# A change to a kernel

A Trainium2 kernel in raw Bass for eight cores. Each change is traced through the code before it is run; then its result is given, and at the end why.

## The inputs

The reference program's inputs, by name, type and shape, before any split over the cores:

~~~text
L0_attn_a_x: float32 [2, 2048, 256]
L0_attn_a_wq: float32 [256, 48]
L0_attn_a_wk: float32 [256, 48]
L0_attn_a_wv: float32 [256, 256]
L0_attn_a_wo: float32 [256, 256]
L0_attn_a_head_dirs: float32 [16, 3]
L0_attn_a_scale: float32 [1]
L0_attn_b_w_qkv: float32 [768, 256]
L0_attn_b_b_qkv: float32 [768]
L0_attn_b_w_out: float32 [256, 256]
L0_attn_b_b_out: float32 [256]
L0_ffn_router_w: float32 [256, 8]
L0_ffn_router_b: float32 [8]
L0_ffn_expert_w: float32 [8, 256, 256]
L0_ffn_expert_b: float32 [8, 256]
~~~

## The kernel

This version passes the check below. Parts that the changes do not touch are left out, as marked.

~~~python
from contextlib import ExitStack
import numpy as np
import concourse.bass as bass
from concourse import mybir
F32 = mybir.dt.float32
BF16 = mybir.dt.bfloat16
ALU = mybir.AluOpType
ACT = mybir.ActivationFunctionType
AX = mybir.AxisListType.X
ds = bass.ds
P = 128
N_CORES = 8
B, T, C, H = 2, 2048, 256, 16
HD = C // H
KC = C // P
NT = T // P
CH = 4
NCH = NT // CH
CW = CH * P
# ... lines 20 to 23 left out
CHUNK_STEPS = 3
# ... lines 25 to 38 left out
PAIRS = NT // 2
# ... lines 40 to 42 left out
class Linked:
    def __init__(self, eng, sem, base=0):
        self.eng, self.sem, self.base, self.n = eng, sem, base, 0
    def __call__(self, ins):
        self.n += 1
        ins.then_inc(self.sem, 1)
        self.eng.wait_ge(self.sem, self.base + self.n)
def hybrid_kernel(nc, io):
    with ExitStack() as whole:
        def sb(name, shape, dt=F32, ctx=whole):
            return ctx.enter_context(nc.sbuf_tensor(name, shape, dt))
        def ps(name, shape, dt=F32, ctx=whole):
            return ctx.enter_context(nc.psum_tensor(name, shape, dt))
        VO = sb("VO", [P, H, NT, HD])
        STATS = sb("STATS", [P, 2, NT])
        MEAN, RS = STATS[:, 0, :], STATS[:, 1, :]
        identf = sb("identf", [P, P])
        X = sb("X", [P, NT, C])
        own_out = X[:, CH:CH + OWN_TILES, :]
        parts_a = {s: nc.dram_tensor(f"parts_a_{s}", [H, len(A_TERMS), A_D, T], BF16).ap() for s in "qk"}
        parts_b = {s: nc.dram_tensor(f"parts_b_{s}", [H, 3, HD, T], BF16).ap() for s in "qk"}
# ... lines 64 to 78 left out
        def normalise_tile(out, tile):
            return nc.vector.tensor_scalar(out, X[:, ds(tile, 1), :].rearrange("p a n -> p (a n)"),
                                           MEAN[:, ds(tile, 1)], RS[:, ds(tile, 1)], ALU.subtract, ALU.mult)
        def rstd_stage(name):
            with ExitStack() as ctx:
                rooted = ctx.enter_context(nc.semaphore(name + "_rooted"))
# ... lines 85 to 92 left out
        def load_stage():
            with ExitStack() as ctx:
                st = stats_scratch("ld", ctx)
                x_in = [ctx.enter_context(nc.semaphore(f"x_in{c}")) for c in range(NCH)]
                consts_in = ctx.enter_context(nc.semaphore("consts_in"))
                steps = ctx.enter_context(nc.semaphore("ld_steps"))
                with nc.Block() as block:
                    @block.sync
                    def _(sp):
                        for c in range(NCH):
                            sp.dma_start(X[:, c * CH:(c + 1) * CH, :],
                                         io["x"][c * CW:(c + 1) * CW].rearrange("(t p) c -> p t c", p=P)).then_inc(x_in[c], 16)
                        sp.dma_start(identf[:], io["ident"]).then_inc(consts_in, 16)
# ... lines 106 to 111 left out
        def project_a_stage():
            with ExitStack() as ctx:
                def sem(name):
                    return ctx.enter_context(nc.semaphore("pa_" + name))
# ... lines 116 to 119 left out
                xn = sb("pa_xn", [P, CH, C], ctx=ctx)
                xnT = [sb(f"pa_xnT{i}", [P, KC, CW], ctx=ctx) for i in range(2)]
                qk3 = sb("pa_qk3", [112, CW], ctx=ctx)
                z = sb("pa_z", [P, CW], ctx=ctx)
                rest = sb("pa_rest", [P, CW], ctx=ctx)
                part = [sb(f"pa_part{i}", [P, CW], BF16, ctx=ctx) for i in range(3)]
                psT = ps("pa_psT", [P, KC, CW], ctx=ctx)
                psV = ps("pa_psV", [P, CH, C], ctx=ctx)
                psQ = ps("pa_psQ", [P, CW], ctx=ctx)
                psZ = ps("pa_psZ", [P, CW], ctx=ctx)
                weights_in, normed, transposed, xnT_ready = sem("weights_in"), sem("normed"), sem("transposed"), sem("xnT_ready")
                v_ready, v_taken, q_ready, q_taken = sem("v_ready"), sem("v_taken"), sem("q_ready"), sem("q_taken")
                z_ready, z_taken, split, stored = sem("z_ready"), sem("z_taken"), sem("split"), sem("stored")
                with nc.Block() as block:
                    @block.sync
                    def _(sp):
# ... lines 136 to 140 left out
                        for c in range(0, NCH):
                            sp.wait_ge(split, c * 3 + 3)
                            for s, half in (("q", 0), ("k", 1)):
                                for j, terms in enumerate(A_TERMS):
                                    src = part[terms[half]][64 * half:64 * half + 64, :]
                                    dst = parts_a[s][0:H, j, :, ds(c * CW, CW)]
                                    sp.dma_start(dst, src).then_inc(stored, 16)
                        sp.wait_ge(stored, NCH * n_store * 16)
                    @block.vector
                    def _(dve):
                        def normalise(n):
                            dve.wait_ge(transposed, n)
                            for t in range(CH):
                                normalise_tile(xn[:, t, :], n * CH + t).then_inc(normed, 1)
                        normalise(0)
                        for n in range(NCH):
# ... lines 157 to 160 left out
                            dve.wait_ge(v_ready, n + 1)
                            for t in range(CH):
                                dst = VO[:, :, n * CH + t, :]
                                nc.vector.tensor_copy(dst, psV[:, t, :].rearrange("p (h d) -> p h d", h=H)).then_inc(v_taken, 1)
                            dve.wait_ge(z_taken, n * 3 + 2)
                            nc.vector.tensor_tensor(rest[:], z[:], part[0][:], ALU.subtract).then_inc(split, 1)
                            dve.wait_ge(z_taken, n * 3 + 3)
                            nc.vector.tensor_tensor(part[2][:], rest[:], part[1][:], ALU.subtract).then_inc(split, 2)
                    @block.scalar
                    def _(act):
                        def copy_turned(n, par):
                            act.wait_ge(transposed, n + 1)
                            nc.scalar.activation(xnT[par][:], psT[:], ACT.Copy).then_inc(xnT_ready, 1)
                        act.wait_ge(weights_in, 64)
                        copy_turned(0, 0)
                        for n in range(NCH):
                            if n + 1 < NCH:
                                act.wait_ge(v_ready, n)
                                copy_turned(n + 1, (n + 1) % 2)
                            act.wait_ge(z_ready, n + 1)
                            act.wait_ge(stored, n * (2 * len(A_TERMS) * 16))
                            nc.scalar.activation(z[:], psZ[:], ACT.Copy, scale=qscale[:]).then_inc(z_taken, 1)
                            act.wait_ge(z_taken, n * 3 + 1)
                            nc.scalar.activation(part[0][:], z[:], ACT.Copy).then_inc(z_taken, 1)
                            act.wait_ge(split, n * 3 + 1)
                            nc.scalar.activation(part[1][:], rest[:], ACT.Copy).then_inc(z_taken, 1)
                    @block.tensor
                    def _(pe):
                        def turn(n):
                            pe.wait_ge(xnT_ready, n)
                            for t in range(CH):
                                pe.wait_ge(normed, n * CH + (t + 1))
                                for k in range(KC):
                                    last = nc.tensor.transpose(psT[:, k, t * P:(t + 1) * P], xn[:, t, k * P:(k + 1) * P], identf[:])
                            last.then_inc(transposed, 1)
                        pe.wait_ge(weights_in, 64)
                        turn(0)
                        for n in range(NCH):
                            tokens = xnT[n % 2]
                            pe.wait_ge(xnT_ready, n + 1)
# ... lines 201 to 209 left out
                            pe.wait_ge(v_taken, n * CH)
# ... lines 211 to 214 left out
                            last.then_inc(v_ready, 1)
# ... lines 216 to 224 left out
        def attention_a_stage():
# ... lines 226 to 231 left out
            with ExitStack() as ctx:
                def sem(name):
                    return ctx.enter_context(nc.semaphore("aa_" + name))
# ... lines 235 to 254 left out
                psT = ps("aa_psT", [P, CH, P], ctx=ctx)
# ... lines 256 to 267 left out
                summed, max_steps, clear_steps = sem("summed"), sem("max_steps"), sem("clear_steps")
# ... lines 269 to 276 left out
                with nc.Block() as block:
                    @block.sync
                    def _(sp):
                        sp.wait_ge(cleared, 1)
                        sp.dma_start(upper[:, BANK - P:], io["masks"][0]).then_inc(masks_in, 16)
                        def load(head, q, k, row, done):
                            for side, dst in (("q", q), ("k", k)):
                                src = parts_a[side][ds(head, 1)].rearrange("a e r t -> (a e r) t")
                                sp.dma_start(dst[row:row + A_ROWS, :], src).then_inc(done, 16)
# ... lines 286 to 311 left out
                    def _(dve):
                        link = Linked(dve, clear_steps)
# ... lines 314 to 326 left out
                        nc.vector.tensor_copy(identb[:], identf[:]).then_inc(consts, 1)
                        dve.wait_ge(masks_in, 16)
                        def normalise(head):
                            dve.wait_ge(u_turned, head + 1)
                            nc.vector.reciprocal(rsum[:], u_view[:, :, :, HD]).then_inc(summed, 1)
                            dve.wait_ge(summed, head + 1)
                            nc.vector.tensor_tensor(head_out(head), u_view[:, :, :, 0:HD],
                                                    rsum[:].unsqueeze(3).broadcast_to([P, CH, CH, HD]),
                                                    ALU.mult).then_inc(normalised, 1)
# ... lines 336 to 364 left out
                    def _(pool):
# ... lines 366 to 373 left out
                        def copy_values(head, par):
                            src = VO[:, ds(head, 1), :, :].rearrange("p a t d -> p (a t) d")
                            nc.gpsimd.tensor_copy(vst[par][:, :, 0:HD], src).then_inc(v_copied, 1)
                        def split_max(head):
                            pool.wait_ge(max_steps, head * max_links + max_links)
                            pool.wait_ge(m_turned, head)
                            high, mid, low = (mparts[:, i * NT:(i + 1) * NT] for i in range(3))
# ... lines 381 to 401 left out
                    def _(act):
                        def copy_acc(head):
                            act.wait_ge(pv_done, head * NT + NT)
                            act.wait_ge(u_turned, head)
                            nc.scalar.activation(u[:], acc[:], ACT.Copy).then_inc(acc_copied, 1)
                        def copy_max_row(head):
                            act.wait_ge(m_turned, head + 1)
                            act.wait_ge(m_in, head * 16)
                            nc.scalar.activation(mrow[:], psM[0:3 * NT, :], ACT.Copy).then_inc(m_row, 1)
# ... lines 411 to 426 left out
                    def _(pe):
# ... lines 428 to 499 left out
                        pe.wait_ge(normalised, H - 1)
                        turn_out(H - 1)
        def out_project_stage(name, w_name, b_name, load_next, n_chunks):
            with ExitStack() as ctx:
                def sem(n):
                    return ctx.enter_context(nc.semaphore(f"{name}_{n}"))
                by_head = n_chunks == NCH
                w = sb(f"{name}_w", [P, KC, C], ctx=ctx)
                bias = sb(f"{name}_bias", [P, C], ctx=ctx)
# ... lines 509 to 511 left out
                psT = [ps(f"{name}_psT{i}", [P, KC, CW], ctx=ctx) for i in range(2)]
                psY = [ps(f"{name}_psY{i}", [P, CH, C], ctx=ctx) for i in range(2)]
                w_in, by_token, turned, oT_ready = sem("w_in"), sem("by_token"), sem("turned"), sem("oT_ready")
                y_ready, added, stat_steps = sem("y_ready"), sem("added"), sem("stat_steps")
                n_in = 16 + (16 if b_name else 0)
                with nc.Block() as block:
                    @block.sync
                    def _(sp):
                        sp.dma_start(w[:], io[w_name].rearrange("(k p) n -> p k n", p=P)).then_inc(w_in, 16)
                        if b_name:
                            sp.dma_start(bias[:], io[b_name]).then_inc(w_in, 16)
                        load_next(sp)
                    if by_head:
                        @block.scalar
                        def _(act):
                            for c in range(n_chunks):
                                if c >= 2:
                                    act.wait_ge(turned, c - 1)
# ... lines 530 to 534 left out
                    def _(pe):
                        def front(c):
# ... lines 537 to 544 left out
                            last.then_inc(turned, 1)
                        def back(c):
# ... lines 547 to 555 left out
                        pe.wait_ge(w_in, n_in)
# ... lines 557 to 562 left out
                    def _(dve):
                        def front(c):
# ... lines 565 to 567 left out
                            dve.wait_ge(turned, c + 1)
                            nc.vector.tensor_copy(oT[par][:], psT[par][:]).then_inc(oT_ready, 1)
                        def back(c):
                            link = Linked(dve, stat_steps, c * (CHUNK_STEPS + (1 if b_name else 0)))
# ... lines 572 to 575 left out
                            nc.vector.tensor_tensor(x_chunk, psY[c % 2][:], x_chunk, ALU.add).then_inc(added, 1)
                            dve.wait_ge(added, c + 1)
                            chunk_stats(link, c, st)
                        dve.wait_ge(w_in, n_in)
# ... lines 580 to 584 left out
        def ffn_weights(name, ctx):
# ... lines 586 to 590 left out
            w_in = ctx.enter_context(nc.semaphore(f"{name}_w_in"))
            def load(sp):
                for k in range(KC):
                    sp.dma_start(ew[:, k, :, :], io["expert_w"][:, k * P:(k + 1) * P, :].rearrange("e p d -> p e d")).then_inc(w_in, 16)
                sp.dma_start(eb[:], io["expert_b"]).then_inc(w_in, 16)
                sp.dma_start(rw[:], io["router_w"].rearrange("(k p) n -> p k n", p=P)).then_inc(w_in, 16)
                sp.dma_start(rb[:], io["router_b"]).then_inc(w_in, 16)
                sp.dma_start(countdown[:], io["countdown"]).then_inc(w_in, 16)
            return (ew, eb, rw, rb, countdown, w_in), load
        def ffn_stage(name, weights, n_chunks, stats_after):
            ew, eb, rw, rb, countdown, w_in = weights
            HALF = NE // 2
            with ExitStack() as ctx:
                def sem(n):
                    return ctx.enter_context(nc.semaphore(f"{name}_{n}"))
                xn = sb(f"{name}_xn", [P, CH, C], ctx=ctx)
                xnT = [sb(f"{name}_xnT{i}", [P, KC, CW], ctx=ctx) for i in range(2)]
# ... lines 608 to 615 left out
                psT = ps(f"{name}_psT", [P, KC, CW], ctx=ctx)
# ... lines 617 to 620 left out
                normed, turned, xnT_ready = sem("normed"), sem("turned"), sem("xnT_ready")
# ... lines 622 to 633 left out
                with nc.Block() as block:
                    @block.scalar
                    def _(act):
                        def copy_turned(n, par):
                            act.wait_ge(turned, n + 1)
                            nc.scalar.activation(xnT[par][:], psT[:], ACT.Copy).then_inc(xnT_ready, 1)
                        def chunk(n, par, more):
# ... lines 641 to 643 left out
                            nc.scalar.activation(gateT[:], psG, ACT.Copy).then_inc(gateT_ready, 1)
# ... lines 645 to 650 left out
                    def _(pe):
                        pe.wait_ge(w_in, 96)
                        def turn(n):
                            for t in range(CH):
                                pe.wait_ge(normed, n * CH + (t + 1))
                                for k in range(KC):
                                    last = nc.tensor.transpose(psT[:, k, t * P:(t + 1) * P], xn[:, t, k * P:(k + 1) * P], identf[:])
                            last.then_inc(turned, 1)
                        def expert_unit(n, par, u):
# ... lines 660 to 662 left out
                            for pair in range(0, HALF, 2):
                                for k in range(KC):
                                    e = half * HALF + pair
                                    last = nc.tensor.matmul(psE[u % 2][:, pair:pair + 2, :], xnT[par][:, k, t * P:(t + 1) * P],
                                                            ew[:, k, e:e + 2, :], start=(k == 0), stop=(k == KC - 1))
                            last.then_inc(e_ready, 1)
                        def chunk(n, par, more):
                            pe.wait_ge(xnT_ready, n + 1)
                            for t in range(CH):
                                for k in range(KC):
                                    last = nc.tensor.matmul(psL[:, t, :], xnT[par][:, k, t * P:(t + 1) * P], rw[:, k, :],
                                                            start=(k == 0), stop=(k == KC - 1))
# ... lines 675 to 678 left out
                            for t in range(CH):
                                last = nc.tensor.transpose(psG[:, t, :], gate[:, t, :], identf[:])
# ... lines 681 to 686 left out
                            for u in range(3, units):
                                if u == 5 and more:
                                    turn(n + 1)
                                expert_unit(n, par, u)
                        turn(0)
# ... lines 692 to 694 left out
                    def _(dve):
                        dve.wait_ge(w_in, 96)
                        def normalise(n):
                            dve.wait_ge(turned, n)
                            for t in range(CH):
                                normalise_tile(xn[:, t, :], n * CH + t).then_inc(normed, 1)
                        def route(n):
                            link = Linked(dve, router_steps, n * router_links)
                            dve.wait_ge(logits_ready, n + 1)
                            link(nc.vector.tensor_tensor(logit[:], psL, over_tokens(rb[:]), ALU.add))
                            link(nc.vector.tensor_reduce(top[:], logit[:], AX, ALU.max))
                            nc.vector.tensor_tensor(logit[:], logit[:], over_experts(top[:]), ALU.subtract).then_inc(shifted, 1)
                            dve.wait_ge(exped, n + 1)
                            link(nc.vector.tensor_reduce(total[:], prob[:], AX, ALU.add))
                            link(nc.vector.reciprocal(total[:], total[:]))
                            link(nc.vector.tensor_tensor(prob[:], prob[:], over_experts(total[:]), ALU.mult))
                            link(nc.vector.tensor_reduce(top[:], prob[:], AX, ALU.max))
                            link(nc.vector.tensor_tensor(hit[:], prob[:], over_experts(top[:]), ALU.is_equal))
                            link(nc.vector.tensor_tensor(hit[:], hit[:], over_tokens(countdown[:]), ALU.mult))
                            link(nc.vector.tensor_reduce(top[:], hit[:], AX, ALU.max))
                            link(nc.vector.tensor_tensor(hit[:], hit[:], over_experts(top[:]), ALU.is_equal))
                            nc.vector.tensor_tensor(gate[:], hit[:], prob[:], ALU.mult).then_inc(gated, 1)
                            dve.wait_ge(gated, n + 1)
                        def chunk(n, more):
                            route(n)
                            link = Linked(dve, x_steps, n * x_links)
                            for u in range(units):
                                t, half = u // 2, u % 2
                                if u == 2:
                                    dve.wait_ge(bias_ready, n + 1)
                                    x_chunk = X[:, ds(n * CH, CH), :]
                                    link(nc.vector.tensor_tensor(x_chunk, psB[:], x_chunk, ALU.add))
                                dve.wait_ge(e_ready, n * units + (u + 1))
                                x_tile = X[:, ds(n * CH + t, 1), :].rearrange("p a n -> p (a n)")
                                for e in range(HALF):
                                    g = half * HALF + e
                                    link(nc.vector.scalar_tensor_tensor(x_tile, psE[u % 2][:, e, :], gate[:, t, g:g + 1],
                                                                        x_tile, ALU.mult, ALU.add))
                                if u == 3 and more:
                                    normalise(n + 1)
                            if stats_after:
                                chunk_stats(link, n, st)
                        normalise(0)
                        for n in range(n_chunks):
                            chunk(n, n + 1 < n_chunks)
        def project_b_stage():
            with ExitStack() as ctx:
                def sem(name):
                    return ctx.enter_context(nc.semaphore("pb_" + name))
# ... lines 744 to 751 stand in the diff
                rest = sb("pb_rest", [P, HB, CW], ctx=ctx)
# ... lines 753 to 769 stand in the diff
                        sp.dma_start(w[:], io["w_qkv"].rearrange("(k p) n -> p k n", p=P)).then_inc(w_in, 16)
# ... lines 771 to 884 stand in the diff
            n_units = NT * per_tile
            q_runs = [(0, 3), (1, 2), (2, 1)]
            k_runs = [3, 2, 1]
            K1 = HD * sum(terms for _, terms in q_runs)
            K2 = K1 + 1
            bank_parts = [(tile, c) for tile in BY_PE for c in range(0, T, BANK)]
            runs = [tiles for p in range(PAIRS) for tiles in [[i for i in (2 * p, 2 * p + 1) if i not in BY_PE]] if tiles]
            run_of = {i: r for r, tiles in enumerate(runs) for i in tiles}
            run_after = {p: [r for r, tiles in enumerate(runs) if tiles[0] // 2 == p] for p in range(PAIRS)}
            n_runs, n_bank_parts = len(runs), len(bank_parts)
            beside_clips, pair_cols = 3 * T // 2, 2 * T
            early = [(k * beside_clips, (k + 1) * beside_clips) for k in range(PAIRS)]
            by_pool = (NT - 1) * T
            squares = early + [(c, min(c + pair_cols, by_pool)) for c in range(PAIRS * beside_clips, by_pool, pair_cols)]
            squares_of = [next(k + 1 for k, (_, c1) in enumerate(squares) if c1 >= min((p + 1) * pair_cols, by_pool)) for p in range(PAIRS)]
            with ExitStack() as ctx:
                def sem(name):
                    return ctx.enter_context(nc.semaphore("ab_" + name))
                f = sb("ab_f", [P, NT, T], ctx=ctx)
                spare = [X[:, NT // 2 + CH * i:NT // 2 + CH * (i + 1), :].rearrange("p t c -> p (t c)").bitcast(BF16) for i in range(2)]
                qs = [sb("ab_qs", [P, T], BF16, ctx=ctx)[:], spare[0]]
                ks = [sb("ab_ks", [P, T], BF16, ctx=ctx)[:], spare[1]]
                neg = sb("ab_neg", [P, NT, T], mybir.dt.uint8, ctx=ctx)
                two = sb("ab_two", [P, P], mybir.dt.uint8, ctx=ctx)
                minus_one = sb("ab_minus_one", [P, P], BF16, ctx=ctx)
                per_right = sb("ab_per_right", [P, P], ctx=ctx)
                vst = sb("ab_vst", [P, NT, 32], ctx=ctx)
                u = sb("ab_u", [P, P], ctx=ctx)
                least = sb("ab_least", [P, OWN_TILES], ctx=ctx)
                rsum = sb("ab_rsum", [P, OWN_TILES], ctx=ctx)
                ncol = sb("ab_ncol", [P, NT], ctx=ctx)
                psC = ps("ab_psC", [P, RING, BANK], ctx=ctx)
                psX = [ps(f"ab_psX{i}", [P, BANK], ctx=ctx) for i in range(2)]
                sums = ps("ab_sums", [P, 4, P], ctx=ctx)
                acc, psT = sums[:, 0, :], sums[:, 1, :]
                rcol = sums[:, 2, 0:NT]
                u_view = psT.rearrange("p (j e) -> p j e", j=OWN_TILES)
                two8 = two[:].bitcast(mybir.dt.float8e4)
                neg8 = neg[:].bitcast(mybir.dt.float8e4)
                cleared, stacks_in = sem("cleared"), [sem("stacks_in0"), sem("stacks_in1")]
                c_ready, c_taken = sem("c_ready"), sem("c_taken")
                neg_ready = sem("neg_ready")
                squared, self_squared = sem("squared"), sem("self_squared")
                rooted, arctaned = sem("rooted"), sem("arctaned")
# ... lines 929 to 945 left out
                with nc.Block() as block:
                    @block.sync
                    def _(sp):
                        def load(head):
                            row = 0
                            for part, terms in q_runs:
                                src = parts_b["q"][head:head + 1, part].broadcast_to([terms, HD, T])
                                sp.dma_start(qs[head % 2][row:row + terms * HD, :], src).then_inc(stacks_in[head % 2], 16)
                                row += terms * HD
                            row = 0
                            for terms in k_runs:
                                src = parts_b["k"][head:head + 1, 0:terms].rearrange("a e d t -> (a e d) t")
                                sp.dma_start(ks[head % 2][row:row + terms * HD, :], src).then_inc(stacks_in[head % 2], 16)
                                row += terms * HD
# ... lines 960 to 966 left out
                    def _(pe):
                        def unit(head, kind, n):
# ... lines 969 to 971 left out
                            for a in range(2):
                                back = 3 - a
                                out = psC[:, bank_of(this, a), :]
                                if this >= back:
                                    pe.wait_ge(c_taken, this - back + 1)
# ... lines 977 to 1012 left out
                        for h in range(H):
# ... lines 1014 to 1032 left out
                            nc.tensor.transpose(psT, u[:], identf[:]).then_inc(u_turned, 1)
                    @block.vector
                    def _(dve):
# ... lines 1036 to 1044 left out
                        nc.vector.tensor_scalar(two[:], identf[:], TWO8, None, ALU.mult).then_inc(cleared, 1)
# ... lines 1046 to 1057 left out
                        def tangents(head, p):
                            dve.wait_ge(rooted, head * PAIRS + p + 1)
# ... lines 1060 to 1064 left out
                        def half_angles(head, run):
# ... lines 1066 to 1068 left out
                            nc.vector.scalar_tensor_tensor(tiles, neg[:, first:last + 1, :], float(np.pi) / 2 / ONE8, tiles,
                                                           ALU.mult, ALU.subtract).then_inc(halved, 1)
                        def scale_values(head, p):
                            tiles = slice(2 * p, 2 * p + 2)
                            link = Linked(dve, scale_steps, (head * PAIRS + p) * scale_links)
# ... lines 1074 to 1076 left out
                            nc.vector.tensor_tensor(vst[:, tiles, 0:HD], VO[:, head, tiles, :],
                                                    rcol[:, tiles].unsqueeze(2).broadcast_to([P, 2, HD]), ALU.mult).then_inc(scaled, 1)
# ... lines 1079 to 1082 left out
                        def normalise(head):
                            link = Linked(dve, out_steps, head * out_links)
                            dve.wait_ge(u_turned, head + 1)
                            link(nc.vector.tensor_scalar(least[:], u_view[:, :, HD + 1], 1e-12, None, ALU.mult))
                            link(nc.vector.tensor_tensor(rsum[:], u_view[:, :, HD], least[:], ALU.max))
                            link(nc.vector.reciprocal(rsum[:], rsum[:]))
                            link(nc.vector.tensor_tensor(own_out[:, :, head * HD:(head + 1) * HD], u_view[:, :, 0:HD],
                                                         rsum[:].unsqueeze(2).broadcast_to([P, OWN_TILES, HD]), ALU.mult))
# ... lines 1091 to 1112 left out
                    def _(pool):
                        for h in range(1, H):
                            for k, (c0, c1) in enumerate(squares):
                                pool.wait_ge(neg_ready, h * NT + 2 * min(k + 1, PAIRS))
                                cols = flat(0, NT - 1)[:, c0:c1]
                                nc.gpsimd.tensor_tensor(cols, cols, cols, ALU.mult).then_inc(squared, 1)
                    @block.scalar
                    def _(act):
                        def root_pair(head, p):
                            pair = flat(2 * p, 2 * p + 1)
                            rest = pair if head == 0 else f[:, NT - 1, :] if p == PAIRS - 1 else None
                            if rest is not None:
                                act.wait_ge(neg_ready, head * NT + 2 * p + 2)
                                nc.scalar.activation(rest, rest, ACT.Square).then_inc(self_squared, 1)
                                act.wait_ge(self_squared, p + 1 if head == 0 else PAIRS + head)
                            if head > 0:
                                act.wait_ge(squared, (head - 1) * len(squares) + squares_of[p])
                            nc.scalar.activation(pair, pair, ACT.Abs_reciprocal_sqrt, bias=1.0, scale=-1.0).then_inc(rooted, 1)
                        def log_run(head, run):
                            tiles = flat(runs[run][0], runs[run][-1])
                            act.wait_ge(halved, head * n_runs + run + 1)
                            nc.scalar.activation(tiles, tiles, ACT.Ln, bias=1.0, scale=2.0).then_inc(logged, 1)
# ... lines 1135 to 1169 left out
        def own_first_stage():
            with ExitStack() as ctx:
# ... lines 1172 to 1175 left out
                steps = ctx.enter_context(nc.semaphore("of_steps"))
                with nc.Block() as block:
# ... lines 1178 to 1181 left out
                    def _(dve):
# ... lines 1183 to 1185 left out
                        link = Linked(dve, steps)
# ... lines 1187 to 1248 left out
    for core in range(N_CORES):
# ... lines 1250 to 1267 left out
~~~

## The check

Each version is built for the chip and then run in the instruction-level simulator with its race detector on. The run must end, and the outputs must be finite and agree with the reference within bounds. A version can fail by a data race, a semaphore race, a deadlock, NaN or inf, wrong values, a read of memory that it has not written, or a refusal by the build. The simulator fills memory that was never written with NaN and refuses most reads of bytes that still belong to an earlier tile.

## Change 1, to the kernel above

~~~diff
--- before.py
+++ after.py
@@ -744,8 +744,8 @@
                 HB = 2 * C // P
                 w = sb("pb_w", [P, KC, 3 * C], ctx=ctx)
                 bias = sb("pb_bias", [P, 3 * C], ctx=ctx)
-                xn = sb("pb_xn", [P, CH, C], ctx=ctx)
-                xnT = sb("pb_xnT", [P, KC, CW], ctx=ctx)
+                xn = [sb(f"pb_xn{i}", [P, CH, C], ctx=ctx) for i in range(2)]
+                xnT = [sb(f"pb_xnT{i}", [P, KC, CW], ctx=ctx) for i in range(2)]
                 qk = [sb(f"pb_qk{i}", [P, CH, 2 * C], ctx=ctx) for i in range(2)]
                 square = sb("pb_square", [P, CH, 2 * C], ctx=ctx)
                 norm = sb("pb_norm", [P, CH * 2 * H], ctx=ctx)
@@ -753,17 +753,16 @@
                 part = [sb(f"pb_part{i}", [P, HB, CW], BF16, ctx=ctx) for i in range(3)]
                 psT = ps("pb_psT", [P, KC, CW], ctx=ctx)
                 psQK = [ps(f"pb_psQK{i}", [P, 2 * C], ctx=ctx) for i in range(2)]
-                psR = ps("pb_psR", [P, HB, CW], ctx=ctx)
-                psV = psT[:].rearrange("p k (t n) -> p (k t) n", n=C)
+                psR = ps("pb_psR", [P, HB // 2, CW], ctx=ctx)
+                psV = ps("pb_psV", [P, CH, C], ctx=ctx)
                 w_in, normed, turned, xnT_ready = sem("w_in"), sem("normed"), sem("turned"), sem("xnT_ready")
                 qk_ready, qk_taken, v_ready, v_taken = sem("qk_ready"), sem("qk_taken"), sem("v_ready"), sem("v_taken")
                 squared, summed, rooted, norm_steps = sem("squared"), sem("summed"), sem("rooted"), sem("norm_steps")
                 unit_ready, unit_turned = sem("unit_ready"), sem("unit_turned")
-                high, rested, mid, rested2, low, stored = (sem(x) for x in ("high", "rested", "mid", "rested2", "low", "stored"))
+                high, rested, mid, low, stored = (sem(x) for x in ("high", "rested", "mid", "low", "stored"))
                 n_stores = 3 * HB
-                def batches(eng, beside):
-                    for c in range(NCH + 1):
-                        beside(c if c < NCH else None, c - 1 if c > 0 else None)
+                def side(s):
+                    return slice(s * HB // 2, (s + 1) * HB // 2)
                 with nc.Block() as block:
                     @block.sync
                     def _(sp):
@@ -771,114 +770,167 @@
                         sp.dma_start(bias[:], io["b_qkv"]).then_inc(w_in, 16)
                         for n in range(NCH):
                             for i, made in enumerate((high, mid, low)):
-                                sp.wait_ge(made, n + 1)
-                                for blk in range(HB):
-                                    side, heads = "qk"[blk // 2], (blk % 2) * (H // 2)
-                                    dst = parts_b[side][heads:heads + H // 2, i, :, ds(n * CW, CW)]
-                                    sp.dma_start(dst, part[i][:, blk, :]).then_inc(stored, 16)
+                                for s in range(2):
+                                    sp.wait_ge(made, 2 * n + s + 1)
+                                    for blk in range(s * HB // 2, (s + 1) * HB // 2):
+                                        heads = (blk % 2) * (H // 2)
+                                        dst = parts_b["qk"[s]][heads:heads + H // 2, i, :, ds(n * CW, CW)]
+                                        sp.dma_start(dst, part[i][:, blk, :]).then_inc(stored, 16)
                         sp.wait_ge(stored, NCH * n_stores * 16)
                     @block.scalar
                     def _(act):
-                        def beside(front, back):
-                            if front is not None:
-                                n = front
-                                act.wait_ge(turned, n + 1)
-                                nc.scalar.activation(xnT[:], psT[:], ACT.Copy).then_inc(xnT_ready, 1)
-                            if back is not None:
-                                m = back
-                                act.wait_ge(summed, m + 1)
-                                nc.scalar.activation(norm[:], norm[:], ACT.Sqrt).then_inc(rooted, 1)
-                                act.wait_ge(unit_turned, m + 1)
-                                act.wait_ge(stored, m * (n_stores * 16))
-                                nc.scalar.activation(part[0][:], psR[:], ACT.Copy).then_inc(high, 1)
-                            if front is not None:
-                                act.wait_ge(qk_taken, n * CH + CH)
-                                act.wait_ge(summed, n)
-                                nc.scalar.activation(square[:], qk[front % 2][:], ACT.Square).then_inc(squared, 1)
-                            if back is not None:
-                                act.wait_ge(rested, m + 1)
-                                nc.scalar.activation(part[1][:], rest[:], ACT.Copy).then_inc(mid, 1)
-                        batches(act, beside)
+                        def copy_turned(n):
+                            act.wait_ge(turned, n + 1)
+                            nc.scalar.activation(xnT[n % 2][:], psT[:], ACT.Copy).then_inc(xnT_ready, 1)
+                        def root(m):
+                            act.wait_ge(summed, m + 1)
+                            nc.scalar.activation(norm[:], norm[:], ACT.Sqrt).then_inc(rooted, 1)
+                        def high_part(m, s):
+                            act.wait_ge(unit_turned, 2 * m + s + 1)
+                            act.wait_ge(stored, m * (n_stores * 16))
+                            nc.scalar.activation(part[0][:, side(s), :], psR[:], ACT.Copy).then_inc(high, 1)
+                        def mid_part(m, s):
+                            act.wait_ge(rested, 2 * m + s + 1)
+                            nc.scalar.activation(part[1][:, side(s), :], rest[:, side(s), :], ACT.Copy).then_inc(mid, 1)
+                        def squares(n):
+                            act.wait_ge(qk_taken, n * CH + CH)
+                            act.wait_ge(summed, n)
+                            nc.scalar.activation(square[:], qk[n % 2][:], ACT.Square).then_inc(squared, 1)
+                        copy_turned(0)
+                        for n in range(NCH + 1):
+                            m = n - 1
+                            if m >= 0:
+                                root(m)
+                                high_part(m, 0)
+                            if n + 1 < NCH:
+                                copy_turned(n + 1)
+                            if m >= 0:
+                                mid_part(m, 0)
+                            if n < NCH:
+                                squares(n)
+                            if m >= 0:
+                                high_part(m, 1)
+                                mid_part(m, 1)
                     @block.gpsimd
                     def _(pool):
-                        for n in range(0, NCH):
-                            pool.wait_ge(mid, n + 1)
-                            nc.gpsimd.tensor_tensor(part[2][:], rest[:], part[1][:], ALU.subtract).then_inc(low, 1)
+                        for n in range(NCH):
+                            for s in range(2):
+                                pool.wait_ge(mid, 2 * n + s + 1)
+                                nc.gpsimd.tensor_tensor(part[2][:, side(s), :], rest[:, side(s), :], part[1][:, side(s), :],
+                                                        ALU.subtract).then_inc(low, 1)
                     @block.tensor
                     def _(pe):
                         pe.wait_ge(w_in, 32)
-                        def beside(front, back):
-                            if front is not None:
-                                n = front
-                                pe.wait_ge(v_taken, n * CH)
+                        def turn(n):
+                            pe.wait_ge(xnT_ready, n)
+                            for t in range(CH):
+                                pe.wait_ge(normed, n * CH + (t + 1))
+                                for k in range(KC):
+                                    last = nc.tensor.transpose(psT[:, k, t * P:(t + 1) * P], xn[n % 2][:, t, k * P:(k + 1) * P], identf[:])
+                            last.then_inc(turned, 1)
+                        def project_qk(n, t):
+                            if n * CH + t >= 2:
+                                pe.wait_ge(qk_taken, n * CH + t - 1)
+                            for k in range(KC):
+                                last = nc.tensor.matmul(psQK[t % 2][:], xnT[n % 2][:, k, t * P:(t + 1) * P], w[:, k, 0:2 * C],
+                                                        start=(k == 0), stop=(k == KC - 1))
+                            last.then_inc(qk_ready, 1)
+                        def project_v(n, t):
+                            if n > 0:
+                                pe.wait_ge(v_taken, (n - 1) * CH + 2 * (t // 2) + 2)
+                            for k in range(KC):
+                                last = nc.tensor.matmul(psV[:, t, :], xnT[n % 2][:, k, t * P:(t + 1) * P], w[:, k, 2 * C:3 * C],
+                                                        start=(k == 0), stop=(k == KC - 1))
+                            last.then_inc(v_ready, 1)
+                        def turn_units(m, s):
+                            pe.wait_ge(unit_ready, m + 1)
+                            if 2 * m + s > 0:
+                                pe.wait_ge(rested, 2 * m + s)
+                            for b, blk in enumerate(range(s * HB // 2, (s + 1) * HB // 2)):
                                 for t in range(CH):
-                                    pe.wait_ge(normed, n * CH + (t + 1))
-                                    for k in range(KC):
-                                        last = nc.tensor.transpose(psT[:, k, t * P:(t + 1) * P], xn[:, t, k * P:(k + 1) * P], identf[:])
-                                last.then_inc(turned, 1)
-                                pe.wait_ge(xnT_ready, n + 1)
-                                for t in range(CH):
-                                    pe.wait_ge(qk_taken, n * CH + max(t - 1, 0))
-                                    for k in range(KC):
-                                        last = nc.tensor.matmul(psQK[t % 2][:], xnT[:, k, t * P:(t + 1) * P], w[:, k, 0:2 * C],
-                                                                start=(k == 0), stop=(k == KC - 1))
-                                    last.then_inc(qk_ready, 1)
-                                    if t == 1 and back is not None:
-                                        turn_units(back, back % 2)
-                                for t in range(CH):
-                                    for k in range(KC):
-                                        last = nc.tensor.matmul(psV[:, t, :], xnT[:, k, t * P:(t + 1) * P], w[:, k, 2 * C:3 * C],
-                                                                start=(k == 0), stop=(k == KC - 1))
-                                last.then_inc(v_ready, 1)
-                            else:
-                                turn_units(back, back % 2)
-                        def turn_units(n, par):
-                            pe.wait_ge(unit_ready, n + 1)
-                            pe.wait_ge(rested, n)
-                            for blk in range(HB):
-                                for t in range(CH):
-                                    last = nc.tensor.transpose(psR[:, blk, t * P:(t + 1) * P], qk[par][:, t, blk * P:(blk + 1) * P], identf[:])
+                                    last = nc.tensor.transpose(psR[:, b, t * P:(t + 1) * P], qk[m % 2][:, t, blk * P:(blk + 1) * P], identf[:])
                             last.then_inc(unit_turned, 1)
-                        batches(pe, beside)
+                        turn(0)
+                        for n in range(NCH):
+                            pe.wait_ge(xnT_ready, n + 1)
+                            for t in range(3):
+                                project_qk(n, t)
+                            if n > 0:
+                                turn_units(n - 1, 0)
+                            project_qk(n, 3)
+                            if n + 1 < NCH:
+                                turn(n + 1)
+                            project_v(n, 0)
+                            project_v(n, 1)
+                            if n > 0:
+                                turn_units(n - 1, 1)
+                            project_v(n, 2)
+                            project_v(n, 3)
+                        for s in range(2):
+                            turn_units(NCH - 1, s)
                     @block.vector
                     def _(dve):
-                        dve.wait_ge(w_in, 32)
-                        def beside(front, back):
-                            if front is not None:
-                                n = front
-                                dve.wait_ge(turned, n)
-                                for t in range(CH):
-                                    normalise_tile(xn[:, t, :], n * CH + t).then_inc(normed, 1)
-                            if back is not None:
-                                m = back
-                                unit_vectors(m, qk[back % 2])
-                            if front is not None:
-                                dve.wait_ge(unit_turned, max(front - 1, 0))
-                                for t in range(CH):
-                                    dve.wait_ge(qk_ready, n * CH + (t + 1))
-                                    nc.vector.tensor_tensor(qk[front % 2][:, t, :], psQK[t % 2][:], bias[:, 0:2 * C], ALU.add).then_inc(qk_taken, 1)
-                            if back is not None:
-                                dve.wait_ge(high, m + 1)
-                                dve.wait_ge(low, m)
-                                nc.vector.tensor_tensor(rest[:], psR[:], part[0][:], ALU.subtract).then_inc(rested, 1)
-                            if front is not None:
-                                dve.wait_ge(v_ready, n + 1)
-                                for t in range(CH):
-                                    dst = VO[:, :, front * CH + t, :]
-                                    nc.vector.tensor_tensor(dst, psV[:, t, :].rearrange("p (h d) -> p h d", h=H),
-                                                            bias[:, 2 * C:].rearrange("p (h d) -> p h d", h=H), ALU.add).then_inc(v_taken, 1)
-                        def unit_vectors(n, qk):
-                            link = Linked(dve, norm_steps, n * 2)
-                            dve.wait_ge(squared, n + 1)
-                            dve.wait_ge(unit_ready, n)
+                        def normalise(n):
+                            if n >= 2:
+                                dve.wait_ge(turned, n - 1)
+                            for t in range(CH):
+                                normalise_tile(xn[n % 2][:, t, :], n * CH + t).then_inc(normed, 1)
+                        def take_qk(n, t):
+                            dve.wait_ge(qk_ready, n * CH + (t + 1))
+                            nc.vector.tensor_tensor(qk[n % 2][:, t, :], psQK[t % 2][:], bias[:, 0:2 * C], ALU.add).then_inc(qk_taken, 1)
+                        def take_v(n, t):
+                            dve.wait_ge(v_ready, n * CH + t + 1)
+                            nc.vector.tensor_tensor(VO[:, :, n * CH + t, :], psV[:, t, :].rearrange("p (h d) -> p h d", h=H),
+                                                    bias[:, 2 * C:].rearrange("p (h d) -> p h d", h=H), ALU.add).then_inc(v_taken, 1)
+                        def sum_squares(m):
+                            dve.wait_ge(squared, m + 1)
+                            dve.wait_ge(unit_ready, m)
                             nc.vector.tensor_reduce(norm[:], square[:].rearrange("p t (h d) -> p (t h) d", d=HD), AX, ALU.add).then_inc(summed, 1)
-                            dve.wait_ge(rooted, n + 1)
+                        def inverse_norms(m):
+                            link = Linked(dve, norm_steps, m * 2)
+                            dve.wait_ge(rooted, m + 1)
                             link(nc.vector.tensor_scalar(norm[:], norm[:], 1e-12, None, ALU.max))
                             link(nc.vector.reciprocal(norm[:], norm[:]))
-                            qk_heads = qk[:].rearrange("p t (h d) -> p (t h) d", d=HD)
-                            nc.vector.tensor_tensor(qk_heads, qk_heads, norm[:].unsqueeze(2).broadcast_to([P, CH * 2 * H, HD]),
+                        def unit_vectors(m):
+                            heads = qk[m % 2][:].rearrange("p t (h d) -> p (t h) d", d=HD)
+                            nc.vector.tensor_tensor(heads, heads, norm[:].unsqueeze(2).broadcast_to([P, CH * 2 * H, HD]),
                                                     ALU.mult).then_inc(unit_ready, 1)
-                        batches(dve, beside)
+                        def take_rest(m, s):
+                            dve.wait_ge(high, 2 * m + s + 1)
+                            if m > 0:
+                                dve.wait_ge(low, 2 * (m - 1) + s + 1)
+                            nc.vector.tensor_tensor(rest[:, side(s), :], psR[:], part[0][:, side(s), :], ALU.subtract).then_inc(rested, 1)
+                        normalise(0)
+                        dve.wait_ge(w_in, 32)
+                        for n in range(NCH + 1):
+                            m = n - 1
+                            if m >= 0:
+                                sum_squares(m)
+                            if n < NCH:
+                                if n >= 2:
+                                    dve.wait_ge(unit_turned, 2 * (n - 1))
+                                take_qk(n, 0)
+                            if m >= 0:
+                                inverse_norms(m)
+                            if n < NCH:
+                                take_qk(n, 1)
+                            if m >= 0:
+                                unit_vectors(m)
+                            if n < NCH:
+                                take_qk(n, 2)
+                                if n + 1 < NCH:
+                                    normalise(n + 1)
+                                take_qk(n, 3)
+                            if m >= 0:
+                                take_rest(m, 0)
+                            if n < NCH:
+                                take_v(n, 0)
+                                take_v(n, 1)
+                            if m >= 0:
+                                take_rest(m, 1)
+                            if n < NCH:
+                                take_v(n, 2)
+                                take_v(n, 3)
         def attention_b_stage():
             UNIT = 2 * BANK
             per_tile, per_pair = T // UNIT, 2 * T // UNIT
~~~

### Trace

1. The diff, hunk by hunk.
 - SBUF: `xn` and `xnT` become pairs.
 - PSUM: `psR` shrinks to `[P, HB // 2, CW]`; `psV` stops being a view of `psT` and becomes its own `[P, CH, C]`. `rested2` goes, `batches` goes, and `side(s)` appears.
 - Sync: stores wait for `made` at `2 * n + s + 1`, two blocks at a time.
 - Scalar: `copy_turned`, `root`, `high_part`, `mid_part` and `squares`, in a new order.
 - Gpsimd: `low` is made in two halves.
 - Tensor: `turn(n + 1)` runs early, the V matmuls signal `v_ready` per tile, and `turn_units` works per side.
 - Vector: `take_qk`, `take_v` and `take_rest` are interleaved per tile or side.

2. Space. HB = 2*256/128 = 4. Each of `psT` (2*512 fp32), `psR` (2*512) and `psV` (4*256) is 4096 bytes per partition, so two banks each; the two `psQK` take one bank each. That makes 2+2+2+2 = 8 banks, exactly the PSUM of a core. SBUF grows by 4096 + 4096 bytes per partition; the growth is small and the whole sum cannot be formed because other allocations are left out. Gpsimd's operands `part` and `rest` are SBUF, so they are legal there.

3. Does the schedule lock up? Trip n=0: DVE `normalise(0)`, PE `turn(0)`, ACT `copy_turned(0)`. PE `project_qk(0,2)` waits `qk_taken` >= 1, given by `take_qk(0,0)`. DVE `normalise(1)` precedes `take_qk(0,3)`, so PE `turn(1)` has `normed` 8 and `xnT_ready` 1. ACT `squares(0)` waits `qk_taken` 4. Nothing circles.
 Trip n=1: `sum_squares(0)` meets `squared` 1, `root(0)` gives `rooted` 1, and `unit_vectors(0)` follows `take_qk(1,1)`. PE `turn_units(0,0)` meets `unit_ready` 1, ACT `high_part(0,0)` meets `unit_turned` 1, and `copy_turned(2)` meets `turned` 3 after PE `turn(2)`. `take_rest(0,0)` gives `rested` 1, so `mid_part(0,0)` and PE `turn_units(0,1)` go. `squares(1)` needs `qk_taken` 8, reached before `take_rest(0,0)`. `high_part(0,1)` and `take_rest(0,1)` follow.
 Last trip n=4: PE ends with `turn_units(3,0)` and `turn_units(3,1)`, waiting `rested` 6 and 7, which DVE supplies. It ends.

4. Are `xn` and `xnT` overwritten early? `normalise(2)` waits `turned` >= 1, set by the last transpose of `turn(0)`. `copy_turned(n + 1)` overwrites the half used by chunk n-1. Its wait `turned` >= n+2 is fired by `turn(n + 1)`, issued after `project_v(n-1, 3)`. The Trainium skill's TensorE page states that matmuls start and complete in program order, so the older readers are done. `turn(n)` itself waits `xnT_ready` >= n before reusing `psT`.

5. Does `qk` keep its contents? `take_qk(2,0)` overwrites `qk[0]`; DVE first waits `unit_turned` >= 2, both sides of chunk 0. The ACT read in `squares(0)` ended before `squared` 1, already waited on by `sum_squares(0)`. `project_qk(n,t)` waits `qk_taken` >= 4n+t-1, the take two tiles back, which is the former user of that `psQK` bank.

6. Does `psR` collide, now that both sides share it? `turn_units(m, s)` waits `rested` >= 2m+s, the previous side's last read. ACT's `high_part` read precedes it, since `take_rest` waits `high` >= 2m+s+1. PE, ACT and DVE therefore take the two banks in turn.

7. Do `part` and `rest` survive? `high_part(1,0)` waits `stored` >= 192. Each chunk has 12 stores of 16, and no store of chunk 1 can be issued before that increment of `high`, so the count means every store of chunk 0 ended. `mid_part(1,s)` follows on ACT, and the pool's `part[2]` write follows `mid`. `take_rest(1,0)` waits `low` >= 1 for the matching half of `rest`; `low` implies `mid`. Closed.

8. `psV` across chunks. A row `psV[:, t, :]` is 1024 bytes, so tiles 0 and 1 share one 2 KiB bank and tiles 2 and 3 the other. PE waits `pe.wait_ge(v_taken, (n - 1) * CH + 2 * (t // 2) + 2)`. At n=1, t=0 that is 2, at t=2 it is 4: both tiles of the old bank have been taken. The previous chunk's reads are ordered before the new writes by whole bank.

9. `psV` inside one chunk: does the read of tile 0 meet the write of tile 1? PE runs `project_v(n, 0)` then `project_v(n, 1)`. Each ends with `last.then_inc(v_ready, 1)`. At n=0 the second has no wait at all; at n=1 its wait is `v_taken` >= 2, already met for tile 0.
 DVE runs `take_v(n, 0)` behind `dve.wait_ge(v_ready, n * CH + t + 1)`, which is 1 at n=0. At that value only tile 0 is known complete. DVE then reads bytes 0..1023 of the bank on all 128 partitions, while PE may be writing bytes 1024..2047 of the same bank and partitions.
 A possible closing order: at n=0, DVE's preceding instruction is `take_qk(0,3)`, which waits `qk_ready` 4. PE's increment for that comes before `turn(1)` and the V matmuls, so it orders nothing. No wait makes `project_v(0,1)` finish first, and none makes PE hold until `v_taken` 1.

10. Does disjointness of columns save it? The Trainium skill's PSUM page says a TensorE write and a VectorE read on one bank and quadrant at once collide even at disjoint columns, and tells the author to guard by bank. Both operands cover all four quadrants. Tile 1's `start=(k == 0)` clears the bank's written bits, not tile 0's data, so values are not the issue; the concurrent bank access is.

11. The same pair recurs. `take_v(n, 2)` waits only `4n+3`, while `project_v(n, 3)`, issued directly after `project_v(n, 2)`, writes the second bank. At n=1, DVE stands behind `take_rest(0,0)`, which may shift the timing, but no semaphore relates `project_v(1,1)` to `take_v(1,0)`. The removed code waited for one `v_ready` after all four tiles; that protection left with the block.

12. Weighing. The ping-pong buffers, the halves of `psR`, the stores and the progress of all engines close. What stays open is the bank shared by two V tiles, met first in chunk 0, where DVE is free to read as soon as tile 0 is signalled and PE goes straight on to tile 1. The remaining doubt is whether the detector judges this pair by bank rather than by bytes. The forecast is a PSUM bank conflict between `take_v(0, 0)` and `project_v(0, 1)`.

Verdict before the run: it fails with a data race (chance of passing: 17 in 100).

### Result

The version failed with a data race.

~~~text
PsumBankConflict: PSUM bank conflict (core 0): DVE READ(pb_psV) and the earlier PE WRITE(pb_psV) both use PSUM bank 6, partitions 0-31, and nothing orders them: the earlier instruction is PE instruction #2680 and engine DVE is only synchronized with PE instructions through #2678.
Prior Instruction I-10414 :  PE Matmult out=[dt.float32@pb_psV_set+256:[[1024, 128], [1, 256]]] in=[dt.float32@pb_w_set+1280:[[1536, 128], [1, 256]], dt.float32@pb_xnT0_set+640:[[1024, 128], [1, 128]]] start_tensor_calc=False stop_tensor_calc=True tile_size=(128, 128) tile_position=(0, 0)  update:S[pb_v_ready]++1
Current Instruction I-10619 : DVE TensorTensor wait:S[pb_v_ready]>=1 out=[dt.float32@VO_set:[[4096, 128], [256, 16], [1, 16]]] in=[dt.float32@pb_psV_set:[[1024, 128], [1, 256]], dt.float32@pb_bias_set+512:[[768, 128], [1, 256]]] op=AluOpType.add  update:S[pb_v_taken]++1
~~~

## Trying a fix

Step 9 found it. The DVE read waits `S[pb_v_ready]>=1`, covering tile 0 through PE #2678. PE #2680 writes `pb_psV_set+256`, tile 1, in the same bank 6. Both tiles of a bank must be signalled before either take; step 11's second pair needs the same.

~~~diff
--- before.py
+++ after.py
@@ -880,5 +880,5 @@
                             nc.vector.tensor_tensor(qk[n % 2][:, t, :], psQK[t % 2][:], bias[:, 0:2 * C], ALU.add).then_inc(qk_taken, 1)
                         def take_v(n, t):
-                            dve.wait_ge(v_ready, n * CH + t + 1)
+                            dve.wait_ge(v_ready, n * CH + 2 * (t // 2) + 2)
                             nc.vector.tensor_tensor(VO[:, :, n * CH + t, :], psV[:, t, :].rearrange("p (h d) -> p h d", h=H),
                                                     bias[:, 2 * C:].rearrange("p (h d) -> p h d", h=H), ALU.add).then_inc(v_taken, 1)
~~~

Tiles 0 and 1 are now taken at `v_ready` 4n+2, tiles 2 and 3 at 4n+4, so PE has finished the bank; its existing `v_taken` wait guards the next chunk. The later counts close no cycle: `project_v(n, 1)` precedes `turn_units(n - 1, 1)`, and `project_v(n, 3)` needs only older takes. No memory is added. The remaining risk is a second fault hidden behind the first, perhaps in a left-out later stage. Chance of passing: 91 in 100.

The patched version passed the check.

The pass confirms that waiting for both tiles of a bank removes the conflict without a deadlock; the patched version was not run on a chip. The patch cures the fault. It gives up the overlap of `take_v(n, 0)` with `project_v(n, 1)`, and of `take_v(n, 2)` with `project_v(n, 3)`, and keeps the rest of the change. No run tested the two banks separately. The try's "must be signalled before either take" is one way only: a PE wait for the first take before the bank's second tile is written would order the pair too, and was not tried.

## Why change 1 failed

The Trainium skill's PSUM page gives the deciding rule: two engines at once on one bank and quadrant collide, even at disjoint columns. Before the change, a single `v_ready` increment after all four tiles kept DVE off both banks until PE had finished them.

On a chip the harm would come where the accesses overlap: the same page reports `PSUM_COLLISION`, status 1004 and wrong reads.

The trace in hindsight. The forecast was right. Steps 9 and 10 decided it, the first with the missing order and the second with the rule for a shared bank. Step 10's clause that values are not the issue holds only for the written bits and tile 0's stored data: on a chip the overlapping read itself can return wrong values.

The result settles the doubt in step 12, whether the detector judges by bank or by bytes: it reported the pair although the columns differ.

Step 11's further pair, `take_v(n, 2)` against `project_v(n, 3)`, is the same fault in the other bank, and the message does not name it. The patched version does not have it, since its wait there is 4n + 4.

To carry over. When a semaphore that covered several matmuls is split to count each tile, work out how many tiles share a 2 KiB PSUM bank. The reader's wait must cover every write to that bank, in the quadrants that it reads, that PE can issue without waiting for the reader.
